# A change to a kernel

A Trainium2 kernel in raw Bass. Each change is traced through the code before it is run; then its result is given, and at the end why.

## The inputs

From the reference program:

~~~python
kernel_name = 'mk_gnn_preln_d4_gnn_r64_9f0d3f'
~~~

The reference program's inputs, by name, type and shape:

~~~text
x: float32 [50000, 128]
src: int32 [25000]
dst: int32 [25000]
edge_attr_16: float32 [25000, 16]
L0_gnn_Ws: float32 [5, 128, 128]
L0_gnn_Wes: float32 [5, 16, 128]
L0_gnn_a_srcs: float32 [5, 128]
L0_gnn_a_dsts: float32 [5, 128]
L0_gnn_a_edges: float32 [5, 128]
L0_gnn_biases: float32 [5, 128]
L0_gnn_mid_ws: float32 [3, 128, 128]
L1_gnn_W: float32 [128, 128]
L1_gnn_b_lin: float32 [128]
L1_gnn_alpha: float32 [1, 4, 64]
L1_gnn_bias: float32 [128]
L2_gnn_nbr_w: float32 [128, 128]
L2_gnn_self_w: float32 [128, 128]
L2_gnn_b: float32 [128]
L3_gnn_Ws0: float32 [128, 256]
L3_gnn_Wn0: float32 [128, 256]
L3_gnn_b0: float32 [256]
L3_gnn_Ws1: float32 [256, 256]
L3_gnn_Wn1: float32 [256, 256]
L3_gnn_b1: float32 [256]
L3_gnn_Ws2: float32 [256, 128]
L3_gnn_Wn2: float32 [256, 128]
L3_gnn_b2: float32 [128]
~~~

## The kernel

This version passes the check below. Parts that the changes do not touch are left out, as marked.

~~~python
import math
from contextlib import ExitStack
import concourse.bass as bass
from concourse import mybir
F32 = mybir.dt.float32
I32 = mybir.dt.int32
U8 = mybir.dt.uint8
ACT = mybir.ActivationFunctionType
ALU = mybir.AluOpType
AX = mybir.AxisListType.X
P = 128
D = 128
MAC = 512
K4 = MAC // P
# ... lines 15 to 18 left out
class Signals:
    SOFT = ("slot", "put", "x_in", "ns_zero", "soft")
    kept = []
    def __init__(self, nc, tag):
        self.nc, self.tag, self.stack, self.named, self.taken = nc, tag, ExitStack(), {}, 0
# ... lines 24 to 31 left out
    def end(self):
        if self.taken:
            first = min(s.num for s in self.kept)
            self.nc.gpsimd.dma_reset(range(first, first + len(self.kept)))
        for s in self.named.values():
            self.nc.gpsimd.sem_clear(s)
        self.nc.all_engine_barrier()
        self.stack.close()
def node_rows(t, g, n):
    if isinstance(g, int):
        r = min(g * MAC, n - MAC)
        return t[r:r + MAC, :].rearrange("(p k) f -> p k f", k=K4)
    v = t[0:n // MAC * MAC, :].rearrange("(g p k) f -> g p k f", p=P, k=K4)
    return v[bass.ds(g, 1)].rearrange("a p k f -> p (a k) f")
def edge_rows(t, m):
    v = t.rearrange("(m k p) f -> m p k f", p=P, k=K4)
    return v[m] if isinstance(m, int) else v[bass.ds(m, 1)].rearrange("a p k f -> p (a k) f")
def chunk(t, m, w):
    return t[:, m * w:(m + 1) * w] if isinstance(m, int) else t[:, bass.ds(m * w, w)]
class Dims:
    def __init__(self, n, e):
        self.N, self.E = n, e
        self.NM = -(-n // MAC)
        self.NM += self.NM % 2
        self.NP = self.NM * MAC
        self.EM = -(-e // MAC)
        self.ET, self.EP, self.QP = 4 * self.EM, MAC * self.EM, 2 * self.EM
        self.U = 7 if self.EM % 7 == 0 else 1
        assert n >= (self.NM - 1) * MAC and self.QP <= P
# ... lines 61 to 66 left out
def prepare_edges(nc, c, src, dst, ea):
    d, S = c.d, Signals(nc, "edges")
    QP, ET, E, NP = d.QP, d.ET, d.E, d.NP
# ... lines 70 to 72 left out
        def sb(name, shape, dt=F32):
            return st.enter_context(nc.sbuf_tensor(f"{S.tag}_{name}", shape, dt))
# ... lines 75 to 83 left out
        block = st.enter_context(nc.Block())
# ... lines 85 to 128 left out
            v.tensor_copy(dR[:], di[:]).then_inc(S("rows"), 1)
# ... lines 130 to 141 left out
            v.tensor_scalar(c.last[:, 255:256], dR[:, 255:256], nf[:], None, ALU.not_equal).then_inc(S("last"), 1)
# ... lines 143 to 188 left out
def prepare_tiles(nc, c):
    d, S = c.d, Signals(nc, "tiles")
    with ExitStack() as st:
        def sb(name, shape, dt=F32):
            return st.enter_context(nc.sbuf_tensor(f"{S.tag}_{name}", shape, dt))
# ... lines 194 to 200 left out
        block = st.enter_context(nc.Block())
# ... lines 202 to 205 left out
        def _(sp):
            def load(m, pars):
                for b in pars:
                    g = m + b
                    sp.wait_ge(S("bfree"), g + 1)
                    sp.sem_inc(S("sp_pass"), 1)
                    sp.dma_start(db[b][:], bcast(c.dstRow, g)).then_inc(S(f"d_in{b}"), 16)
                    sp.dma_start(sbc[b][:], bcast(c.srcRow, g)).then_inc(S(f"s_in{b}"), 16)
            pairs(sp, d.EM, load)
        @block.scalar
        def _(act):
            def store(m, pars):
                for b in pars:
                    g = m + b
                    act.wait_ge(S("sf_done"), g + 1)
                    act.dma_start(chunk(c.SF, g, 2 * MAC), sf[b][:]).then_inc(S(f"sf_out{b}"), 16)
                    act.wait_ge(S(f"sf_out{b}"), (g - b) * 8 + 16)
                    act.sem_inc(S("sf_free"), 1)
            pairs(act, d.EM, store)
        @block.vector
        def _(v):
# ... lines 227 to 229 left out
            def tiles(m, pars):
                for b in pars:
# ... lines 232 to 236 left out
                    for k in range(K4):
                        col = slice(k * P, (k + 1) * P)
                        v.tensor_scalar(sf[b][:, col], db[b][:, col], c.dstF[:, bass.ds(g * 4 + k, 1)], None, ALU.is_equal)
                        before = db[b][:, k * P - 1:k * P] if k else tail[1 - b][:]
# ... lines 241 to 266 left out
        def _(pool):
            pool.iota(spareI[:], pattern=[[1, 1]], base=d.NP, channel_multiplier=1).then_inc(S("spare"), 1)
    S.end()
def prepare_weights(nc, c, w):
    d, S = c.d, Signals(nc, "weights")
    QP, EL_ROWS = d.QP, 256
    qf, rem = d.E // 256, d.E % 256
    with ExitStack() as st:
        def sb(name, shape, dt=F32):
            return st.enter_context(nc.sbuf_tensor(f"{S.tag}_{name}", shape, dt))
# ... lines 277 to 288 left out
        mid = sb("mid", [P, 3, D])
        ps = st.enter_context(nc.psum_tensor("w_ps", [P, 512], F32))
        psv = st.enter_context(nc.psum_tensor("v_ps", [P, 5, 16], F32))
        block = st.enter_context(nc.Block())
# ... lines 293 to 318 left out
        def _(sp):
            for dst, src in loads:
                sp.dma_start(dst, src).then_inc(S("w_in"), 16)
            sp.wait_ge(S("ea_clear"), 1)
            ea = w["edge_attr_16"]
            sp.dma_start(eat[0:qf, :, :], ea[0:qf * 256, :].rearrange("(q j) f -> q j f", j=256)).then_inc(S("ea_in"), 16)
            if rem:
                sp.dma_start(eat[qf:qf + 1, 0:rem, :], ea[qf * 256:d.E, :].rearrange("(q j) f -> q j f", q=1)).then_inc(S("ea_in2"), 16)
        @block.gpsimd
        def _(pool):
# ... lines 329 to 332 left out
            for g in range(0, total, 64):
                n = min(64, total - g)
                pool.dma_start(c.NS.rearrange("(p a) f -> p a f", p=P)[:, g:g + n, :],
                               c.zero[:].rearrange("p (a f) -> p a f", a=1).broadcast_to([P, n, D])).then_inc(S("ns_zero"), 16)
            pool.wait_ge(S("ns_zero"), 16 * len(range(0, total, 64)))
        @block.vector
        def _(v):
            v.wait_ge(S("w_in"), 16 * len(loads))
            for l in range(5):
# ... lines 342 to 346 left out
                v.tensor_reduce(c.W0[:, l, D:D + 2], prod[:, 0:2, :], AX, ALU.add).then_inc(S("w0_ext"), 1)
            v.memset(c.W5[:, D:D + 8], 0.0)
            v.memset(c.blin[:, D:D + 8], 0.0).then_inc(S("ext_clear"), 1)
# ... lines 350 to 356 left out
            for i in range(3):
                beta = math.log(THETA / (i + 1) + 1.0)
                v.tensor_scalar(mid[:, i, :], mid[:, i, :], beta, None, ALU.mult).then_inc(S("beta_m"), 1)
                v.wait_ge(S("beta_m"), i + 1)
                v.scalar_tensor_tensor(out=c.M[:, i, :], in0=c.ident[:], scalar=1.0 - beta, in1=mid[:, i, :],
                                       op0=ALU.mult, op1=ALU.add).then_inc(S("mid"), 1)
# ... lines 363 to 367 left out
            v.tensor_copy(vbc[:], vcol[:].unsqueeze(2).broadcast_to([16, 5, P])).then_inc(S("vbc"), 1)
# ... lines 369 to 374 left out
            for l in range(5):
                if l:
                    v.wait_ge(S("el"), l)
                v.tensor_tensor(pe_prod[:], eat[:], vrow[:, l, :].unsqueeze(1).broadcast_to([P, 256, 16]), ALU.mult).then_inc(S("ea_prod"), 1)
# ... lines 379 to 381 left out
            v.tensor_scalar(c.bm[:], ps[:, 0:3], 1.0 - ALPHA, None, ALU.mult).then_inc(S("bm"), 1)
        @block.tensor
        def _(pe):
            pe.wait_ge(S("mid"), 3)
# ... lines 386 to 394 left out
class Norm:
    def __init__(self, st, nc, S, name, par):
        def sb(n, shape):
            return [st.enter_context(nc.sbuf_tensor(f"{S.tag}_{name}_{n}{i}", shape, F32)) for i in range(par)]
        self.S, self.name = S, name
        self.st, self.mv, self.ve = sb("st", [P, K4, 6]), sb("mv", [P, K4, 2]), sb("ve", [P, K4])
        self.sd, self.rs, self.nm = sb("sd", [P, K4]), sb("rs", [P, K4]), sb("nm", [P, K4])
    def stats(self, v, b, g, x):
        S, n = self.S, self.name
# ... lines 404 to 407 left out
        S, n = self.S, self.name
# ... lines 409 to 414 left out
        S, n = self.S, self.name
# ... lines 416 to 418 left out
        S, n = self.S, self.name
# ... lines 420 to 422 left out
        S, n = self.S, self.name
        v.wait_ge(S(n + "_sd"), g + 1)
        v.reciprocal(self.rs[b][:], self.sd[b][:]).then_inc(S(n + "_rs"), 1)
    def shift(self, v, b, g):
        S, n = self.S, self.name
        v.wait_ge(S(n + "_rs"), g + 1)
        v.scalar_tensor_tensor(out=self.nm[b][:], in0=self.mv[b][:, :, 0], scalar=-1.0, in1=self.rs[b][:],
                               op0=ALU.mult, op1=ALU.mult).then_inc(S(n + "_nm"), 1)
    def vector(self, v, gb, x):
        for g, b in gb:
            self.stats(v, b, g, x[b])
        for step in (self.moments, self.variance, self.recip, self.shift):
            for g, b in gb:
                step(v, b, g)
    def apply(self, act, b, g, out, x, done):
        S, n = self.S, self.name
        act.wait_ge(S(n + "_nm"), g + 1)
        for k in range(K4):
            last = act.activation(out[:, k, :], x[:, k, :], ACT.Relu, bias=self.nm[b][:, k:k + 1], scale=self.rs[b][:, k:k + 1])
        last.then_inc(done, 1)
def turn(pe, out, src, ident, done):
    for k in range(K4):
        last = pe.transpose(out[:, k * P:(k + 1) * P], src[:, k, :], ident)
    last.then_inc(done, 1)
def turn_back(pe, out, src, ident, done):
    for k in range(K4):
        last = pe.transpose(out[:, k, :], src[:, k * P:(k + 1) * P], ident)
    last.then_inc(done, 1)
def rows_of(pe, out, hT, w, done):
# ... lines 452 to 527 stand in the diff
                for l in (1, 2, 3):
                    for g, b in gb:
                        v.wait_ge(S(f"hp{l}"), g + 1)
                        v.wait_ge(S("x0s"), g + 1)
                        v.scalar_tensor_tensor(out=t[b][:], in0=hp[l][b][:, :, 0:D], scalar=1.0 - ALPHA, in1=x0s[b][:],
                                               op0=ALU.mult, op1=ALU.add).then_inc(S(f"t{l}"), 1)
                    for g, b in gb:
                        v.wait_ge(S(f"z{l}"), g + 1)
                        v.scalar_tensor_tensor(out=tT[b][:], in0=z[b][:], scalar=0.01, in1=z[b][:],
# ... lines 537 to 632 stand in the diff
        self.c, self.S = c, S
        self.low = st.enter_context(nc.sbuf_tensor(f"{S.tag}_low", [4, c.d.QP + 1], F32))
        self.zero = st.enter_context(nc.sbuf_tensor(f"{S.tag}_zero", [4, c.d.QP + 1], F32))
        self.back = st.enter_context(nc.sbuf_tensor(f"{S.tag}_back", [4, c.d.QP + 1], F32))
        self.psE = st.enter_context(nc.psum_tensor(f"{S.tag}_psE", [P, 512], F32))
        self.psC = st.enter_context(nc.psum_tensor(f"{S.tag}_psC", [P, 512], F32))
    def start(self, v):
        S = self.S
        v.memset(self.low[:], -BIG)
        v.memset(self.zero[:], 0.0)
        v.memset(self.back[:], 0.0).then_inc(S("edges_set"), 1)
        v.wait_ge(S("edges_set"), 1)
    def parts(self, kind):
        c, q = self.c, self.c.d.QP
        if kind == "sum":
            return c.contF, c.wholeF, c.runF, self.zero, 0.0, ALU.mult, ALU.add
        if kind == "max":
            return c.negF, c.negWholeF, c.negRunF, self.low, -BIG, ALU.add, ALU.max
        return c.contB, c.wholeB, c.runB, self.back, 0.0, ALU.mult, ALU.add
    def vector(self, v, name, kind, heads, out, vals):
        S, q = self.S, self.c.d.QP
# ... lines 654 to 672 left out
    def tensor(self, pe, name, kind, heads, out):
        S, q, c = self.S, self.c.d.QP, self.c
# ... lines 675 to 677 left out
        pe.transpose(self.psE[0:heads, 0:q], out[0:q, 0:heads, edge], c.ident[0:q, 0:q]).then_inc(S(name + "_end"), 1)
        pe.wait_ge(S(name + "_c"), 1)
        carried = ends[0:heads, 1:q + 1] if kind == "spread" else ends[0:heads, 0:q]
        pe.transpose(self.psC[0:q, 0:heads], carried, c.ident[0:heads, 0:heads]).then_inc(S(name + "_carry"), 1)
def edge_degrees(nc, c):
    d, S = c.d, Signals(nc, "degrees")
    q = d.QP
    with ExitStack() as st:
        def sb(name, h=1):
            return st.enter_context(nc.sbuf_tensor(f"{S.tag}_{name}", [P, h, 256], F32))
# ... lines 688 to 691 left out
        block = st.enter_context(nc.Block())
# ... lines 693 to 711 left out
        def _(pe):
# ... lines 713 to 717 left out
            for j in range(2):
                last = pe.transpose(ps[:, j, 0:q], inv[0:q, 0, j * P:(j + 1) * P], c.ident[0:q, 0:q])
            last.then_inc(S("inv_cols"), 1)
    S.end()
class Gather:
    def __init__(self, st, nc, c, S, width, dt=F32):
        self.c, self.S, self.U = c, S, c.d.U
        self.ring = [st.enter_context(nc.sbuf_tensor(f"{S.tag}_ring{j}", [P, K4, width], dt)) for j in range(self.U)]
        self.ix = [st.enter_context(nc.sbuf_tensor(f"{S.tag}_ix{j}", [P, K4], I32)) for j in range(self.U)]
    def rows(self, pool, table, idx):
        S, U = self.S, self.U
        pool.sem_inc(S("ring_free"), U)
        with pool.Fori(0, self.c.d.EM // U) as i:
            for j in range(U):
                m = i * U + j
                pool.wait_ge(S("ring_free"), m + 1)
                pool.sem_inc(S("pool_pass"), 1)
                pool.tensor_copy(self.ix[j][:], chunk(idx, m, K4)).then_inc(S("ix"), 1)
                pool.wait_ge(S("ix"), m + 1)
                pool.sem_inc(S("pool_pass"), 1)
                for k in range(K4):
                    pool.indirect_dma_start(out=self.ring[j][:, k, :], out_offset=None, in_=table,
                                            in_offset=bass.IndirectOffsetOnAxis(ap=self.ix[j][:, k:k + 1], axis=0)
                                            ).then_inc(S(f"slot{j}"), 16)
    def each(self, eng, use):
        with eng.Fori(0, self.c.d.EM // self.U) as i:
# ... lines 744 to 796 stand in the diff
        g = Gather(st, nc, c, S, table.shape[1])
        block = st.enter_context(nc.Block())
        @block.gpsimd
        def _(pool):
            g.rows(pool, table, c.idxD)
        @block.sync
        def _(sp):
            def store(m, j):
                sp.sem_inc(S("sp_pass"), 1)
                sp.dma_start(edge_rows(target, m), g.ring[j][:]).then_inc(S(f"out{j}"), 16)
            g.each(sp, store)
        @block.vector
        def _(v):
            def use(m, j):
                if scores:
                    v.tensor_copy(chunk(c.SL, m, K4), g.ring[j][:, :, D])
                    v.tensor_copy(chunk(c.SD, m, K4), g.ring[j][:, :, D + 1]).then_inc(S("cols"), 1)
                    v.wait_ge(S("cols"), m + 1)
            with v.Fori(0, d.EM // d.U) as i:
                for j in range(d.U):
                    v.wait_ge(S(f"slot{j}"), i * 64 + 64)
                    use(i * d.U + j, j)
                    v.wait_ge(S(f"out{j}"), i * 16 + 16)
                    v.sem_inc(S("ring_free"), 1)
# ... lines 821 to 830 stand in the diff
    with ExitStack() as st:
        g = Gather(st, nc, c, S, c.TW[l])
        block = st.enter_context(nc.Block())
        @block.gpsimd
        def _(pool):
            g.rows(pool, c.HP[l], c.idxS)
        @block.scalar
        def _(act):
            g.each(act, lambda m, j: act.activation(chunk(c.G, m, MAC).rearrange("p (k f) -> p k f", k=K4),
                                                    g.ring[j][:, :, 0:D], ACT.Copy).then_inc(S("g_copied"), 1))
        @block.vector
        def _(v):
            def use(m, j):
                v.tensor_copy(chunk(c.SS, m, K4 * H).rearrange("p (k h) -> p k h", h=H),
                              g.ring[j][:, :, D:D + H]).then_inc(S("s_copied"), 1)
                v.wait_ge(S("s_copied"), m + 1)
                v.wait_ge(S("g_copied"), m + 1)
                v.sem_inc(S("ring_free"), 1)
            g.each(v, use)
    S.end()
def attention(nc, c, l):
    d, S = c.d, Signals(nc, f"att{l}")
    H = 4 if l == 5 else 1
    q = d.QP
    with ExitStack() as st:
        def sb(name):
            return st.enter_context(nc.sbuf_tensor(f"{S.tag}_{name}", [P, H, 256], F32))
        s, sf, u, y, z = sb("s"), sb("sf"), sb("u"), sb("y"), sb("z")
        runs = Runs(st, nc, c, S)
        psS, psD, psL = (st.enter_context(nc.psum_tensor(f"{S.tag}_ps{n}", [P, H * 2, P], F32)) for n in "SDL")
        if H == 1:
            pad = st.enter_context(nc.psum_tensor(f"{S.tag}_pad", [P, 2, P], F32))
        block = st.enter_context(nc.Block())
# ... lines 864 to 888 left out
        def _(act):
            act.wait_ge(S("s_less"), 1)
            act.activation(s[0:q], s[0:q], ACT.Exp).then_inc(S("exp"), 1)
            act.wait_ge(S("sf_less"), 1)
            act.activation(sf[0:q], sf[0:q], ACT.Exp).then_inc(S("exp"), 1)
# ... lines 894 to 932 left out
def gat_messages(nc, c, l):
    d, S = c.d, Signals(nc, f"msg{l}")
    H = 4 if l == 5 else 1
    TW = c.TW[l]
    with ExitStack() as st:
        def two(name, shape, dt=F32):
            return [st.enter_context(nc.sbuf_tensor(f"{S.tag}_{name}{i}", shape, dt)) for i in range(2)]
        def bank(name, shape):
            return [st.enter_context(nc.psum_tensor(f"{S.tag}_{name}{i}", shape, F32)) for i in range(2)]
# ... lines 942 to 946 left out
        rows = two("rows", [P, K4, D + 8])
        ix = two("ix", [P, K4], I32)
        scrap = two("scrap", [P, 1])
        psA, psM, psR = bank("psA", [P, MAC]), bank("psM", [P, MAC]), bank("psR", [P, K4, 256])
        ln = Norm(st, nc, S, "ln", 2) if l == 4 else None
        block = st.enter_context(nc.Block())
# ... lines 953 to 956 left out
        def k4(t):
            return t[:].rearrange("p (k f) -> p k f", k=K4)
        @block.sync
        def _(sp):
            def load(m, pars):
# ... lines 962 to 964 left out
                    sp.sem_inc(S("sp_pass"), 1)
# ... lines 966 to 975 left out
        def _(pool):
            def body(m, pars):
# ... lines 978 to 984 left out
                if l == 5:
                    for b in pars:
# ... lines 987 to 989 left out
                        pool.sem_inc(S("pool_pass"), 1)
                        pool.tensor_copy(ix[b][:], chunk(c.canonI, g, K4)).then_inc(S("ix"), 1)
                        pool.wait_ge(S("ix"), g + 1)
                        pool.sem_inc(S("pool_pass"), 1)
                        for k in range(K4):
                            pool.indirect_dma_start(out=c.X2, out_offset=bass.IndirectOffsetOnAxis(ap=ix[b][:, k:k + 1], axis=0),
                                                    in_=mix[b][:, k * P:(k + 1) * P], in_offset=None, bounds_check=d.N - 1,
                                                    oob_is_err=False).then_inc(S(f"put{b}"), 16)
# ... lines 998 to 1005 left out
        def _(v):
# ... lines 1007 to 1009 left out
            def body(m, pars):
# ... lines 1011 to 1018 left out
                for b in pars:
                    g = m + b
                    v.wait_ge(S("msg"), g + 3)
                    for k in range(K4):
                        v.wait_ge(S(f"agg{(k - 1) % 4}"), g + 1)
                        before = agg[b][:, k * P - 1:k * P] if k else agg[1 - b][:, MAC - 1:MAC]
# ... lines 1025 to 1027 left out
                for b in pars:
# ... lines 1029 to 1031 left out
                        v.tensor_scalar(hT[b][:], agg[b][:], c.b0col[:], None, ALU.add).then_inc(S("x0"), 1)
                        v.wait_ge(S("x0"), g + 3)
                        v.wait_ge(S(f"x0_out{b}"), (g - b) * 8 + 16)
                        v.tensor_scalar(mix[b][:], hT[b][:], ALPHA, None, ALU.mult).then_inc(S("x0s"), 1)
# ... lines 1036 to 1039 left out
                    else:
                        v.wait_ge(S("turned"), g + 1)
                        bias = c.b4row if l == 4 else c.b5row
# ... lines 1043 to 1126 left out
        def _(pe):
            pe.sem_inc(S("msg"), 2)
            def body(m, pars):
# ... lines 1130 to 1141 left out
                if l == 0:
                    ready, base = "x0", 3
                elif l < 4:
# ... lines 1145 to 1148 left out
                    ready, base = "hT", 1
                else:
# ... lines 1151 to 1159 left out
                    ready, base = "hT", 1
# ... lines 1161 to 1167 left out
def sum_by_source(nc, c):
    d, S = c.d, Signals(nc, "bysrc")
    with ExitStack() as st:
        def two(name, shape, dt=F32):
            return [st.enter_context(nc.sbuf_tensor(f"{S.tag}_{name}{i}", shape, dt)) for i in range(2)]
        x, r, rows = two("x", [P, K4, D]), two("r", [P, K4, D]), two("rows", [P, K4, D])
# ... lines 1174 to 1178 left out
        block = st.enter_context(nc.Block())
        @block.gpsimd
        def _(pool):
            def gathers(g, b):
                pool.wait_ge(S("r"), g + 1)
                pool.sem_inc(S("pool_pass"), 1)
                pool.tensor_copy(gix[b][:], chunk(c.idxD, g, K4)).then_inc(S("gix"), 1)
                pool.wait_ge(S("gix"), g + 1)
                pool.sem_inc(S("pool_pass"), 1)
                for k in range(K4):
                    pool.indirect_dma_start(out=x[b][:, k, :], out_offset=None, in_=c.X2,
                                            in_offset=bass.IndirectOffsetOnAxis(ap=gix[b][:, k:k + 1], axis=0)
                                            ).then_inc(S(f"slot{b}"), 16)
            def adds(g, b):
                pool.wait_ge(S("summed"), g + 1)
                pool.wait_ge(S("put"), g * 64 + 16)
                pool.sem_inc(S("pool_pass"), 1)
                pool.tensor_copy(pix[b][:], chunk(c.accI, g, K4)).then_inc(S("pix"), 1)
                pool.wait_ge(S("pix"), g + 1)
                for k in range(K4):
                    pool.wait_ge(S("put"), g * 64 + k * 16 + 16)
                    pool.sem_inc(S("pool_pass"), 1)
                    pool.indirect_dma_start(out=c.NS, out_offset=bass.IndirectOffsetOnAxis(ap=pix[b][:, k:k + 1], axis=0),
                                            in_=rows[b][:, k, :], in_offset=None, bounds_check=d.NP + P - 1,
                                            oob_is_err=True, compute_op=ALU.add).then_inc(S("put"), 16)
# ... lines 1204 to 1212 left out
        def _(sp):
            def body(m, pars):
                for b in pars:
                    g = m + b
                    sp.wait_ge(S("same"), g + 1)
                    sp.sem_inc(S("sp_pass"), 1)
                    sp.dma_start(sbc[b][:], chunk(c.srcRow.rearrange("(a e) -> a e", a=1), g, MAC).broadcast_to([P, MAC])).then_inc(S(f"s_in{b}"), 16)
            pairs(sp, d.EM, body)
# ... lines 1221 to 1254 left out
            pe.sem_inc(S("rows_free"), 2)
# ... lines 1256 to 1269 left out
                    pe.sem_inc(S("rows_free"), 1)
# ... lines 1271 to 1273 left out
def nodes_sage(nc, c, out):
    d, S = c.d, Signals(nc, "sagen")
    N, NM = d.N, d.NM
    with ExitStack() as st:
        def two(name, shape, dt=F32):
            return [st.enter_context(nc.sbuf_tensor(f"{S.tag}_{name}{i}", shape, dt)) for i in range(2)]
        xin, xk, ns, r, th = two("xin", [P, K4, D]), two("xk", [P, K4, D]), two("ns", [P, K4, D]), two("r", [P, K4, D]), two("th", [P, K4, D])
        nsT, rT, nb = two("nsT", [P, MAC]), two("rT", [P, MAC]), two("nb", [P, K4, D])
# ... lines 1282 to 1284 left out
        ln0, ln1 = Norm(st, nc, S, "ln0", 2), Norm(st, nc, S, "ln1", 2)
        def bank(name):
            return [st.enter_context(nc.psum_tensor(f"{S.tag}_{name}{i}", [P, MAC], F32)) for i in range(2)]
        psT, psW, psO = bank("psT"), bank("psW"), [bank("psOa"), bank("psOb")]
        block = st.enter_context(nc.Block())
        def k4(t):
            return t[:].rearrange("p (k f) -> p k f", k=K4)
        def macros(eng, body):
            if NM // 2 - 1:
                with eng.Fori(0, NM // 2 - 1) as i:
                    body(i * 2, ((i * 2, 0), (i * 2 + 1, 1)))
            body(NM - 2, ((NM - 2, 0), (NM - 1, 1)))
        @block.gpsimd
        def _(pool):
            pool.sem_inc(S("xin_free"), 2)
# ... lines 1300 to 1303 left out
                    pool.sem_inc(S("pool_pass"), 1)
# ... lines 1305 to 1309 left out
                    pool.sem_inc(S("pool_pass"), 1)
                    pool.tensor_copy(xk[b][:], xin[b][:]).then_inc(S("xk"), 1)
                    pool.wait_ge(S("xk"), g + 1)
                    pool.sem_inc(S("xin_free"), 1)
# ... lines 1314 to 1325 left out
                        sp.sem_inc(S("sp_pass"), 1)
# ... lines 1327 to 1329 left out
                    sp.sem_inc(S("rows_free"), 1)
# ... lines 1331 to 1369 left out
            act.sem_inc(S("rows_free"), 2)
            def copies(gb, out_, src, ready, done):
                for g, b in gb:
                    act.wait_ge(S(ready), g + 1)
                    act.activation(out_[b][:], src[b][:], ACT.Copy).then_inc(S(done), 1)
# ... lines 1375 to 1447 left out
    d, S = c.d, Signals(nc, f"sage{s}")
    FI, FO = (1, 2, 2)[s], (2, 2, 1)[s]
    table = (c.R3, c.H[0], c.H[1])[s]
    with ExitStack() as st:
        def two(name, shape, dt=F32):
            return [st.enter_context(nc.sbuf_tensor(f"{S.tag}_{name}{i}", shape, dt)) for i in range(2)]
        def bank(name):
            return [st.enter_context(nc.psum_tensor(f"{S.tag}_{name}{i}", [P, MAC], F32)) for i in range(2)]
        ring, gw = two("ring", [P, K4, FI * D]), two("gw", [P, K4, FI * D])
# ... lines 1457 to 1460 left out
        hd, xd = two("hd", [P, K4, D]), two("xd", [P, K4, D])
        new = [two(f"new{o}_", [P, MAC]) for o in range(FO)]
        rows = two("rows", [P, K4, FO * D])
        scrap = two("scrap", [P, 1])
        psA, psO = [bank("psA0"), bank("psA1")], [bank("psO0"), bank("psO1")]
        block = st.enter_context(nc.Block())
        n_in = 16 * (2 if s == 0 else 3 if s == 1 else 4)
        stores = [f"new_out{o}_" for o in range(FO)] + ["rows_out"] if s < 2 else []
        def k4(t):
            return t[:].rearrange("p (k f) -> p k f", k=K4)
# ... lines 1471 to 1476 left out
                    pool.sem_inc(S("pool_pass"), 1)
                    pool.tensor_copy(gix[b][:], chunk(c.idxS, g, K4)).then_inc(S("gix"), 1)
                    pool.wait_ge(S("gix"), g + 1)
                    pool.sem_inc(S("pool_pass"), 1)
# ... lines 1481 to 1489 left out
                    pool.sem_inc(S("pool_pass"), 1)
                    pool.tensor_copy(six[b][:], chunk(c.canonI, g, K4)).then_inc(S("six"), 1)
                    pool.wait_ge(S("six"), g + 1)
                    pool.sem_inc(S("pool_pass"), 1)
# ... lines 1494 to 1519 left out
                    sp.sem_inc(S("sp_pass"), 1)
# ... lines 1521 to 1659 left out
    rows = d.N + d.EP
    c.TW = [D + 2] * 5 + [D + 8]
    with ExitStack() as st:
        def sb(name, shape, dt=F32):
            return st.enter_context(nc.sbuf_tensor(name, shape, dt))
        def dram(name, shape, dt=F32):
            return nc.dram_tensor(name, shape, dt).ap()
        c.HP = [dram(f"hp_table{l}", (rows, c.TW[l])) for l in range(6)]
        c.X2 = out if stop < 4 else dram("x2_table", (d.N, D))
# ... lines 1669 to 1671 left out
        c.POS = dram("slot_table", (d.NP, 1), I32)
        c.dstRow, c.srcRow = dram("dst_row", (d.EP,)), dram("src_row", (d.EP,))
        c.SF = dram("same_dst_tiles", (P, d.EM * 2 * MAC), U8)
        c.XD = dram("x_of_dst", (d.EP, D))
        c.X0T = dram("x0_of_dst_T", (P, d.EP))
        c.HT = [dram("h1_of_dst_T", (2 * P, d.EP)), dram("h2_of_dst_T", (2 * P, d.EP))]
        c.ident, c.upper, c.zero = sb("ident", [P, P]), sb("upper", [P, P]), sb("zero", [P, D])
        c.contF, c.contB, c.negF = sb("contF", [P, 4, 256]), sb("contB", [P, 4, 256]), sb("negF", [P, 4, 256])
        c.runF, c.runB, c.negRunF = sb("runF", [P, 256]), sb("runB", [P, 256]), sb("negRunF", [P, 256])
        c.last, c.negLast = sb("last", [P, 256]), sb("negLast", [P, 256])
# ... lines 1682 to 1684 left out
        c.canonI, c.idxD, c.idxS, c.accI, c.slotI = (sb(n, [P, d.ET], I32) for n in ("canonI", "idxD", "idxS", "accI", "slotI"))
        c.SS, c.SD, c.SL, c.AL, c.AF = (sb(n, [P, d.ET * 4]) for n in ("score_src", "score_dst", "score_self", "alpha", "alpha_self"))
        c.W0, c.W5, c.M = sb("W0", [P, 5, D + 2]), sb("W5", [P, D + 8]), sb("M", [P, 3, D])
        c.b0row, c.b4row, c.b5row, c.blin = sb("b0row", [P, D]), sb("b4row", [P, D]), sb("b5row", [P, D]), sb("blin", [P, D + 8])
        c.b0col, c.bm = sb("b0col", [P, 1]), sb("bm", [P, 3])
# ... lines 1690 to 1694 left out
        Signals.kept = [st.enter_context(nc.semaphore(f"soft_dma{i}")) for i in range(12)]
# ... lines 1696 to 1730 left out
~~~

## The check

Each version is built for the chip and then run in the instruction-level simulator with its race detector on. The run must end, and the outputs must be finite and agree with the reference within bounds. A version can fail by a data race, a semaphore race, a deadlock, NaN or inf, wrong values, a read of memory that it has not written, or a refusal by the build. The simulator fills memory that was never written with NaN and refuses most reads of bytes that still belong to an earlier tile.

## Change 1, to the kernel above

~~~diff
--- before.py
+++ after.py
@@ -452,76 +452,175 @@
     for k in range(K4):
         last = pe.matmul(out[:, k, 0:w.shape[1]], hT[:, k * P:(k + 1) * P], w, start=True, stop=True)
     last.then_inc(done, 1)
+FLY = 4
+def node_groups(eng, nm, body):
+    full = (nm - 2) // FLY
+    rest = list(range(full * FLY, nm))
+    if full:
+        with eng.Fori(0, full) as i:
+            body([(i * FLY + b, b) for b in range(FLY)])
+    body([(g, b) for b, g in enumerate(rest)])
+def node_groups_ahead(eng, nm, body):
+    full = (nm - 2) // FLY
+    rest = [(g, b) for b, g in enumerate(range(full * FLY, nm))]
+    if full > 1:
+        with eng.Fori(0, full - 1) as i:
+            body([(i * FLY + b, b) for b in range(FLY)], [(i * FLY + FLY + b, b) for b in range(FLY)])
+    if full:
+        body([((full - 1) * FLY + b, b) for b in range(FLY)], rest)
+    body(rest, [])
+def first_group(nm):
+    return [(b, b) for b in range(FLY if (nm - 2) // FLY else nm)]
+def store_rows(sp, S, nm, n, table, g, b, buf, stores):
+    if isinstance(g, int) and g == nm - 1:
+        before = (b - 1) % FLY
+        sp.wait_ge(S(f"st{before}"), ((g - 1 - before) // FLY) * stores * 16 + 16 * n)
+    sp.sem_inc(S("sp_pass"), 1)
+    sp.dma_start(table, buf).then_inc(S(f"st{b}"), 16)
+def pool_alone(pool, c, issue, take, settle):
+    U, n = c.d.U, c.d.EM // c.d.U
+    for j in range(U):
+        issue(j, j)
+    if n > 1:
+        with pool.Fori(1, n) as i:
+            for j in range(U):
+                take(i * U - U + j, j, i - 1)
+            for j in range(U):
+                settle(i * U - U + j, j, i - 1)
+                issue(i * U + j, j)
+    for j in range(U):
+        take((n - 1) * U + j, j, n - 1)
+    for j in range(U):
+        settle((n - 1) * U + j, j, n - 1)
+class PoolJobs:
+    def __init__(self, st, nc, c, S, width=D):
+        self.c, self.S = c, S
+        def sb(name, shape, dt):
+            return [st.enter_context(nc.sbuf_tensor(f"{S.tag}_{name}{j}", shape, dt)) for j in range(c.d.U)]
+        self.ix, self.val = sb("pj_ix", [P, K4], I32), sb("pj_val", [P, K4], I32)
+        self.got = sb("pj_got", [P, K4], I32)
+        self.ring = sb("pj_ring", [P, K4, width], F32)
+        self.base, self.ixs = [0] * c.d.U, 0
+    def gate(self, pool):
+        pool.sem_inc(self.S("pool_pass"), 1)
+    def stage(self, pool, out_in, m):
+        S, n = self.S, len(out_in)
+        for out, src in out_in:
+            pool.tensor_copy(out[:], chunk(src, m, K4)).then_inc(S("pj_ix"), 1)
+        pool.wait_ge(S("pj_ix"), m * n + n + self.ixs)
+        self.gate(pool)
+    def landed(self, pool, j, r, each):
+        pool.wait_ge(self.S(f"slot{j}"), r * each + each + self.base[j])
+        self.gate(pool)
+    def finish(self, copies, each):
+        U, n = self.c.d.U, self.c.d.EM // self.c.d.U
+        self.ixs += copies * self.c.d.EM
+        for j in range(U):
+            self.base[j] += n * each
+    def slots_out(self, pool):
+        c, S, d = self.c, self.S, self.c.d
+        def issue(m, j):
+            self.stage(pool, ((self.ix[j], c.canonI), (self.val[j], c.slotI)), m)
+            for k in range(K4):
+                pool.indirect_dma_start(out=c.POS, out_offset=bass.IndirectOffsetOnAxis(ap=self.ix[j][:, k:k + 1], axis=0),
+                                        in_=self.val[j][:, k:k + 1], in_offset=None, bounds_check=d.N - 1,
+                                        oob_is_err=False).then_inc(S(f"slot{j}"), 16)
+        pool_alone(pool, c, issue, lambda m, j, r: None, lambda m, j, r: self.landed(pool, j, r, 64))
+        self.finish(2, 64)
+    def slots_in(self, pool, tmp):
+        c, S = self.c, self.S
+        def issue(m, j):
+            self.stage(pool, ((self.ix[j], c.idxS),), m)
+            for k in range(K4):
+                pool.indirect_dma_start(out=self.got[j][:, k:k + 1], out_offset=None, in_=c.POS,
+                                        in_offset=bass.IndirectOffsetOnAxis(ap=self.ix[j][:, k:k + 1], axis=0)
+                                        ).then_inc(S(f"slot{j}"), 16)
+        def take(m, j, r):
+            self.landed(pool, j, r, 64)
+            pool.tensor_copy(chunk(tmp, m, K4), self.got[j][:]).then_inc(S("pj_taken"), 1)
+        def settle(m, j, r):
+            pool.wait_ge(S("pj_taken"), m + 1)
+            self.gate(pool)
+        pool_alone(pool, c, issue, take, settle)
+        self.finish(1, 64)
+        pool.tensor_copy(c.idxS[:], tmp[:]).then_inc(S("pj_slots"), 1)
+        pool.wait_ge(S("pj_slots"), 1)
+        self.gate(pool)
+    def dst_rows(self, pool, table, target):
+        c, S = self.c, self.S
+        def issue(m, j):
+            self.stage(pool, ((self.ix[j], c.idxD),), m)
+            for k in range(K4):
+                pool.indirect_dma_start(out=self.ring[j][:, k, :], out_offset=None, in_=table,
+                                        in_offset=bass.IndirectOffsetOnAxis(ap=self.ix[j][:, k:k + 1], axis=0)
+                                        ).then_inc(S(f"slot{j}"), 16)
+        def take(m, j, r):
+            pool.wait_ge(S(f"slot{j}"), r * 80 + 64 + self.base[j])
+            self.gate(pool)
+            pool.dma_start(edge_rows(target, m), self.ring[j][:]).then_inc(S(f"slot{j}"), 16)
+        pool_alone(pool, c, issue, take, lambda m, j, r: self.landed(pool, j, r, 80))
+        self.finish(1, 80)
 def nodes_gat(nc, c, x):
     d, S = c.d, Signals(nc, "gatn")
     N, NM = d.N, d.NM
     with ExitStack() as st:
-        def two(name, shape, dt=F32):
-            return [st.enter_context(nc.sbuf_tensor(f"{S.tag}_{name}{i}", shape, dt)) for i in range(2)]
-        xin, xk, r = two("xin", [P, K4, D]), two("xk", [P, K4, D]), two("r", [P, K4, D])
-        x0, x0s, t = two("x0", [P, K4, D]), two("x0s", [P, K4, D]), two("t", [P, K4, D])
-        rT, tT, z = two("rT", [P, MAC]), two("tT", [P, MAC]), two("z", [P, MAC])
-        hp = [two(f"hp{l}_", [P, K4, c.TW[l]]) for l in range(6)]
-        x1, x1b, x2 = two("x1", [P, K4, D]), two("x1b", [P, K4, D]), two("x2", [P, K4, D])
-        ln0, ln1 = Norm(st, nc, S, "ln0", 2), Norm(st, nc, S, "ln1", 2)
-        psR = [st.enter_context(nc.psum_tensor(f"{S.tag}_psR{i}", [P, K4, 256], F32)) for i in range(2)]
-        psT = [st.enter_context(nc.psum_tensor(f"{S.tag}_psT{i}", [P, MAC], F32)) for i in range(2)]
-        psM = [st.enter_context(nc.psum_tensor(f"{S.tag}_psM{i}", [P, MAC], F32)) for i in range(2)]
+        def each(name, shape, dt=F32):
+            return [st.enter_context(nc.sbuf_tensor(f"{S.tag}_{name}{i}", shape, dt)) for i in range(FLY)]
+        xin, r, x0, x0s = each("xin", [P, K4, D]), each("r", [P, K4, D]), each("x0", [P, K4, D]), each("x0s", [P, K4, D])
+        rT, tT, z = each("rT", [P, MAC]), each("tT", [P, MAC]), each("z", [P, MAC])
+        hp = [each(f"hp{l}_", [P, K4, c.TW[l]]) for l in range(6)]
+        x1, x2 = each("x1", [P, K4, D]), each("x2", [P, K4, D])
+        t = x0
+        tmp = st.enter_context(nc.sbuf_tensor(f"{S.tag}_tmp", [P, d.ET], I32))
+        jobs = PoolJobs(st, nc, c, S)
+        ln0, ln1 = Norm(st, nc, S, "ln0", FLY), Norm(st, nc, S, "ln1", FLY)
+        psR = [st.enter_context(nc.psum_tensor(f"{S.tag}_psR{i}", [P, MAC], F32)) for i in range(FLY)]
+        psT = [st.enter_context(nc.psum_tensor(f"{S.tag}_psT{i}", [P, MAC], F32)) for i in range(FLY)]
         block = st.enter_context(nc.Block())
-        def macros(eng, body):
-            pairs_n = NM // 2 - 1
-            if pairs_n:
-                with eng.Fori(0, pairs_n) as i:
-                    body(i * 2)
-            body(NM - 2)
+        def k4(q):
+            return q[:].rearrange("p (k f) -> p k f", k=K4)
+        def ext(q, n):
+            return q[:, 0:K4 * n].rearrange("p (k f) -> p k f", k=K4)
+        def row(t_, n=D):
+            return t_[:].unsqueeze(1).broadcast_to([P, K4, n])
         @block.gpsimd
         def _(pool):
-            def body(m):
-                for g, b in ((m, 0), (m + 1, 1)):
-                    pool.wait_ge(S("xin_free"), g + 1)
-                    pool.sem_inc(S("pool_pass"), 1)
-                    pool.dma_start(xin[b][:], node_rows(x, g, N)).then_inc(S(f"x_in{b}"), 16)
-                for g, b in ((m, 0), (m + 1, 1)):
-                    pool.wait_ge(S("r"), g + 1)
-                    pool.wait_ge(S("xk_free"), g + 1)
-                    pool.sem_inc(S("pool_pass"), 1)
-                    pool.tensor_copy(xk[b][:], xin[b][:]).then_inc(S("xk"), 1)
-                    pool.wait_ge(S("xk"), g + 1)
-                    pool.sem_inc(S("xin_free"), 1)
-            pool.sem_inc(S("xin_free"), 2)
-            macros(pool, body)
+            jobs.slots_out(pool)
+            jobs.slots_in(pool, tmp)
+            jobs.dst_rows(pool, x, c.XD)
         @block.sync
         def _(sp):
-            def body(m):
+            def load(gb):
+                for g, b in gb:
+                    sp.wait_ge(S("x1"), g + 1)
+                    sp.sem_inc(S("sp_pass"), 1)
+                    sp.dma_start(xin[b][:], node_rows(x, g, N)).then_inc(S(f"x{b}"), 16)
+            def body(gb, ahead):
                 for l in range(6):
-                    for g, b in ((m, 0), (m + 1, 1)):
+                    if l == 5:
+                        load(ahead)
+                    for g, b in gb:
                         sp.wait_ge(S(f"hp{l}"), g + 1)
-                        if isinstance(g, int) and g == NM - 1:
-                            sp.wait_ge(S("st0"), ((NM - 1) // 2) * 112 + 16 * (l + 1))
-                        sp.sem_inc(S("sp_pass"), 1)
-                        sp.dma_start(node_rows(c.HP[l][0:N, :], g, N), hp[l][b][:]).then_inc(S(f"st{b}"), 16)
-                for g, b in ((m, 0), (m + 1, 1)):
+                        store_rows(sp, S, NM, l + 1, node_rows(c.HP[l][0:N, :], g, N), g, b, hp[l][b][:], 7)
+                for g, b in gb:
                     sp.wait_ge(S("x2"), g + 1)
-                    if isinstance(g, int) and g == NM - 1:
-                        sp.wait_ge(S("st0"), ((NM - 1) // 2) * 112 + 112)
-                    sp.sem_inc(S("sp_pass"), 1)
-                    sp.dma_start(node_rows(c.X2[0:N, :], g, N), x2[b][:]).then_inc(S(f"st{b}"), 16)
-                for g, b in ((m, 0), (m + 1, 1)):
-                    sp.wait_ge(S(f"st{b}"), (g - b) * 56 + 112)
+                    store_rows(sp, S, NM, 7, node_rows(c.X2[0:N, :], g, N), g, b, x2[b][:], 7)
+                for g, b in gb:
+                    sp.wait_ge(S(f"st{b}"), (g - b) * (112 // FLY) + 112)
                     sp.sem_inc(S("rows_free"), 1)
-            macros(sp, body)
+            load(first_group(NM))
+            node_groups_ahead(sp, NM, body)
         @block.vector
         def _(v):
-            v.sem_inc(S("xk_free"), 2)
-            v.sem_inc(S("psR_free"), 2)
-            def body(m):
-                gb = ((m, 0), (m + 1, 1))
-                for g, b in gb:
-                    v.wait_ge(S(f"x_in{b}"), (g - b) * 8 + 16)
+            v.sem_inc(S("x1"), FLY)
+            v.sem_inc(S("hp5_free"), FLY)
+            def body(gb):
+                for g, b in gb:
+                    v.wait_ge(S(f"x{b}"), (g - b) * (16 // FLY) + 16)
                 ln0.vector(v, gb, xin)
                 for g, b in gb:
                     v.wait_ge(S("hp0"), g + 1)
-                    v.tensor_tensor(x0[b][:], hp[0][b][:, :, 0:D], c.b0row[:].unsqueeze(1).broadcast_to([P, K4, D]), ALU.add).then_inc(S("x0"), 1)
+                    v.tensor_tensor(x0[b][:], hp[0][b][:, :, 0:D], row(c.b0row), ALU.add).then_inc(S("x0"), 1)
                 for g, b in gb:
                     v.wait_ge(S("x0"), g + 1)
                     v.tensor_scalar(x0s[b][:], x0[b][:], ALPHA, None, ALU.mult).then_inc(S("x0s"), 1)
@@ -537,96 +636,92 @@
                                                op0=ALU.mult, op1=ALU.max).then_inc(S(f"h{l}"), 1)
                 for g, b in gb:
                     v.wait_ge(S("hp4"), g + 1)
-                    v.tensor_tensor(x1[b][:], hp[4][b][:, :, 0:D], c.b4row[:].unsqueeze(1).broadcast_to([P, K4, D]), ALU.add).then_inc(S("x1a"), 1)
+                    v.tensor_tensor(x1[b][:], hp[4][b][:, :, 0:D], row(c.b4row), ALU.add).then_inc(S("x1a"), 1)
                 for g, b in gb:
                     v.wait_ge(S("x1a"), g + 1)
-                    v.wait_ge(S("xk"), g + 1)
-                    v.tensor_tensor(x1[b][:], x1[b][:], xk[b][:], ALU.add).then_inc(S("x1"), 1)
-                for g, b in gb:
-                    v.wait_ge(S("x1"), g + 1)
-                    v.sem_inc(S("xk_free"), 1)
+                    v.tensor_tensor(x1[b][:], x1[b][:], xin[b][:], ALU.add).then_inc(S("x1"), 1)
+                for g, b in gb:
+                    v.wait_ge(S("x1"), g + 1 + FLY)
                 ln1.vector(v, gb, x1)
                 for g, b in gb:
-                    v.tensor_tensor(x1b[b][:], x1[b][:], c.b5row[:].unsqueeze(1).broadcast_to([P, K4, D]), ALU.add).then_inc(S("x1b"), 1)
-                for g, b in gb:
                     v.wait_ge(S("rows5"), g + 1)
-                    v.wait_ge(S("rows_free"), g + 1)
-                    v.tensor_tensor(hp[5][b][:], psR[b][:, :, 0:D + 8], c.blin[:].unsqueeze(1).broadcast_to([P, K4, D + 8]), ALU.add).then_inc(S("hp5"), 1)
+                    v.tensor_tensor(hp[5][b][:, :, 0:D], k4(psR[b]), row(c.blin[:, 0:D]), ALU.add)
+                    v.tensor_tensor(hp[5][b][:, :, D:D + 8], ext(psT[b], 8), c.blin[:, D:D + 8].unsqueeze(1).broadcast_to([P, K4, 8]),
+                                    ALU.add).then_inc(S("hp5"), 1)
                 for g, b in gb:
                     v.wait_ge(S("hp5"), g + 1)
-                    v.sem_inc(S("psR_free"), 1)
-                    v.wait_ge(S("x1b"), g + 1)
-                    v.tensor_tensor(x2[b][:], hp[5][b][:, :, 0:D], x1b[b][:], ALU.add).then_inc(S("x2"), 1)
-            macros(v, body)
+                    v.sem_inc(S("hp5_free"), 1)
+                    v.tensor_tensor(x2[b][:], hp[5][b][:, :, 0:D], row(c.b5row), ALU.add).then_inc(S("x2a"), 1)
+                for g, b in gb:
+                    v.wait_ge(S("x2a"), g + 1)
+                    v.tensor_tensor(x2[b][:], x2[b][:], x1[b][:], ALU.add).then_inc(S("x2"), 1)
+            node_groups(v, NM, body)
         @block.scalar
         def _(act):
-            act.sem_inc(S("rows_free"), 2)
+            act.sem_inc(S("rows_free"), FLY)
             def copies(gb, out, src, ready, done):
                 for g, b in gb:
                     act.wait_ge(S(ready), g + 1)
-                    act.activation(out[b], src[b], ACT.Copy).then_inc(S(done), 1)
-            def body(m):
-                gb = ((m, 0), (m + 1, 1))
+                    act.activation(out[b][:], src[b][:], ACT.Copy).then_inc(S(done), 1)
+            def row_copies(gb, l):
+                for g, b in gb:
+                    act.wait_ge(S(f"rows{l}"), g + 1)
+                    act.activation(hp[l][b][:, :, 0:D], k4(psR[b]), ACT.Copy)
+                    act.activation(hp[l][b][:, :, D:D + 2], ext(psT[b], 2), ACT.Copy).then_inc(S(f"hp{l}"), 1)
+            def body(gb):
                 for g, b in gb:
                     ln0.root(act, b, g)
                 for g, b in gb:
                     ln0.apply(act, b, g, r[b], xin[b], S("r"))
-                copies(gb, [q[:] for q in rT], [q[:] for q in psT], "rTp", "rT")
+                copies(gb, rT, psT, "rTp", "rT")
                 for g, b in gb:
                     act.wait_ge(S("rows_free"), g + 1)
                 for l in range(4):
-                    copies(gb, [q[:] for q in hp[l]], [q[:, :, 0:D + 2] for q in psR], f"rows{l}", f"hp{l}")
+                    row_copies(gb, l)
                     if l == 0:
-                        copies(gb, [q[:] for q in rT], [q[:] for q in psT], "x0Tp", "x0T")
+                        copies(gb, rT, psT, "x0Tp", "x0T")
                     else:
-                        copies(gb, [q[:] for q in rT], [q[:] for q in psT], f"tTp{l}", f"tT{l}")
+                        copies(gb, rT, psT, f"tTp{l}", f"tT{l}")
                         for g, b in gb:
                             act.wait_ge(S(f"mid{l}"), g + 1)
-                            act.activation(z[b][:], psM[b][:], ACT.Identity, bias=c.bm[:, l - 1:l]).then_inc(S(f"z{l}"), 1)
-                copies(gb, [q[:] for q in hp[4]], [q[:, :, 0:D + 2] for q in psR], "rows4", "hp4")
+                            act.activation(z[b][:], psR[b][:], ACT.Identity, bias=c.bm[:, l - 1:l]).then_inc(S(f"z{l}"), 1)
+                row_copies(gb, 4)
                 for g, b in gb:
                     ln1.root(act, b, g)
                 for g, b in gb:
                     ln1.apply(act, b, g, r[b], x1[b], S("r1"))
-                copies(gb, [q[:] for q in rT], [q[:] for q in psT], "r1Tp", "r1T")
-            macros(act, body)
+                copies(gb, rT, psT, "r1Tp", "r1T")
+            node_groups(act, NM, body)
         @block.tensor
         def _(pe):
-            def body(m):
-                gb = ((m, 0), (m + 1, 1))
+            def project(gb, ready, src, w, n, done):
+                for g, b in gb:
+                    pe.wait_ge(S(ready), g + 1)
+                    for k in range(K4):
+                        pe.matmul(k4(psR[b])[:, k, :], src[b][:, k * P:(k + 1) * P], w[:, 0:D], start=True, stop=True)
+                        last = pe.matmul(ext(psT[b], n)[:, k, :], src[b][:, k * P:(k + 1) * P], w[:, D:D + n], start=True, stop=True)
+                    last.then_inc(S(done), 1)
+            def turns(gb, ready, src, done):
+                for g, b in gb:
+                    pe.wait_ge(S(ready), g + 1)
+                    turn(pe, psT[b], src[b], c.ident[:], S(done))
+            def body(gb):
                 for g, b in gb:
                     pe.wait_ge(S("r"), g + 1)
+                    pe.wait_ge(S("hp5_free"), g + 1)
                     turn(pe, psT[b], r[b], c.ident[:], S("rTp"))
-                for g, b in gb:
-                    pe.wait_ge(S("rT"), g + 1)
-                    pe.wait_ge(S("psR_free"), g + 1)
-                    rows_of(pe, psR[b], rT[b], c.W0[:, 0, :], S("rows0"))
-                for g, b in gb:
-                    pe.wait_ge(S("x0"), g + 1)
-                    turn(pe, psT[b], x0[b], c.ident[:], S("x0Tp"))
+                project(gb, "rT", rT, c.W0[:, 0, :], 2, "rows0")
+                turns(gb, "x0", x0, "x0Tp")
                 for l in (1, 2, 3):
-                    for g, b in gb:
-                        pe.wait_ge(S("x0T" if l == 1 else f"h{l - 1}"), g + 1)
-                        pe.wait_ge(S(f"hp{l - 1}"), g + 1)
-                        rows_of(pe, psR[b], rT[b] if l == 1 else tT[b], c.W0[:, l, :], S(f"rows{l}"))
-                    for g, b in gb:
-                        pe.wait_ge(S(f"t{l}"), g + 1)
-                        turn(pe, psT[b], t[b], c.ident[:], S(f"tTp{l}"))
+                    project(gb, "x0T" if l == 1 else f"h{l - 1}", rT if l == 1 else tT, c.W0[:, l, :], 2, f"rows{l}")
+                    turns(gb, f"t{l}", t, f"tTp{l}")
                     for g, b in gb:
                         pe.wait_ge(S(f"tT{l}"), g + 1)
-                        pe.matmul(psM[b][:], c.M[:, l - 1, :], rT[b][:], start=True, stop=True).then_inc(S(f"mid{l}"), 1)
-                for g, b in gb:
-                    pe.wait_ge(S("h3"), g + 1)
-                    pe.wait_ge(S("hp3"), g + 1)
-                    rows_of(pe, psR[b], tT[b], c.W0[:, 4, :], S("rows4"))
-                for g, b in gb:
-                    pe.wait_ge(S("r1"), g + 1)
-                    turn(pe, psT[b], r[b], c.ident[:], S("r1Tp"))
-                for g, b in gb:
-                    pe.wait_ge(S("r1T"), g + 1)
-                    pe.wait_ge(S("hp4"), g + 1)
-                    rows_of(pe, psR[b], rT[b], c.W5[:], S("rows5"))
-            macros(pe, body)
+                        pe.matmul(psR[b][:], c.M[:, l - 1, :], rT[b][:], start=True, stop=True).then_inc(S(f"mid{l}"), 1)
+                project(gb, "h3", tT, c.W0[:, 4, :], 2, "rows4")
+                turns(gb, "r1", r, "r1Tp")
+                project(gb, "r1T", rT, c.W5[:], 8, "rows5")
+            node_groups(pe, NM, body)
     S.end()
 class Runs:
     def __init__(self, st, nc, c, S):
@@ -744,53 +839,6 @@
             for j in range(self.U):
                 eng.wait_ge(self.S(f"slot{j}"), i * 64 + 64)
                 use(i * self.U + j, j)
-def scatter_slots(nc, c):
-    d, S = c.d, Signals(nc, "slots")
-    U = d.U
-    with ExitStack() as st:
-        ix = [st.enter_context(nc.sbuf_tensor(f"{S.tag}_ix{j}", [P, K4], I32)) for j in range(U)]
-        val = [st.enter_context(nc.sbuf_tensor(f"{S.tag}_val{j}", [P, K4], I32)) for j in range(U)]
-        block = st.enter_context(nc.Block())
-        @block.vector
-        def _(v):
-            v.sem_inc(S("free"), U)
-            with v.Fori(0, d.EM // U) as i:
-                for j in range(U):
-                    v.wait_ge(S(f"put{j}"), i * 64 + 64)
-                    v.sem_inc(S("free"), 1)
-        @block.gpsimd
-        def _(pool):
-            with pool.Fori(0, d.EM // U) as i:
-                for j in range(U):
-                    m = i * U + j
-                    pool.wait_ge(S("free"), m + 1)
-                    pool.sem_inc(S("pool_pass"), 1)
-                    pool.tensor_copy(ix[j][:], chunk(c.canonI, m, K4)).then_inc(S("ix"), 1)
-                    pool.tensor_copy(val[j][:], chunk(c.slotI, m, K4)).then_inc(S("ix"), 1)
-                    pool.wait_ge(S("ix"), m * 2 + 2)
-                    pool.sem_inc(S("pool_pass"), 1)
-                    for k in range(K4):
-                        pool.indirect_dma_start(out=c.POS, out_offset=bass.IndirectOffsetOnAxis(ap=ix[j][:, k:k + 1], axis=0),
-                                                in_=val[j][:, k:k + 1], in_offset=None, bounds_check=d.N - 1,
-                                                oob_is_err=False).then_inc(S(f"put{j}"), 16)
-    S.end()
-def gather_slots(nc, c):
-    d, S = c.d, Signals(nc, "slotg")
-    with ExitStack() as st:
-        g = Gather(st, nc, c, S, 1, I32)
-        tmp = st.enter_context(nc.sbuf_tensor(f"{S.tag}_tmp", [P, d.ET], I32))
-        block = st.enter_context(nc.Block())
-        @block.gpsimd
-        def _(pool):
-            g.rows(pool, c.POS, c.idxS)
-        @block.vector
-        def _(v):
-            def use(m, j):
-                v.tensor_copy(chunk(tmp, m, K4), g.ring[j][:, :, 0]).then_inc(S("ring_free"), 1)
-            g.each(v, use)
-            v.wait_ge(S("ring_free"), d.EM + d.U)
-            v.tensor_copy(c.idxS[:], tmp[:]).then_inc(S("idx"), 1)
-    S.end()
 def rows_of_dst(nc, c, tag, table, target, scores=False):
     d, S = c.d, Signals(nc, tag)
     with ExitStack() as st:
@@ -821,10 +869,7 @@
     S.end()
 def edge_setup(nc, c, x):
     edge_degrees(nc, c)
-    scatter_slots(nc, c)
-    gather_slots(nc, c)
     rows_of_dst(nc, c, "hp0d", c.HP[0][0:c.d.N, :], c.HP[0][c.d.N:, :], scores=True)
-    rows_of_dst(nc, c, "xd", x, c.XD)
 def gather_sources(nc, c, l):
     d, S = c.d, Signals(nc, f"src{l}")
     H = 4 if l == 5 else 1
~~~

### Trace

1. Hunks in order.
 - Hunk 1 adds `FLY = 4`, `node_groups`, `node_groups_ahead`, `first_group`, `store_rows`, `pool_alone` and `PoolJobs`. The last uses semaphores `slot{j}`, `pj_ix`, `pj_taken`, `pj_slots` and ring buffers.
 - In the same hunk `nodes_gat` moves from two buffers to four, drops `xk`, `x1b` and `psM`, and sets `t = x0`. PSUM becomes `psR` x4 and `psT` x4. Input loads move to the sync queue and increment `S(f"x{b}")`.
 - Hunk 2 finishes `nodes_gat`: `hp5_free`, `x2a`, `row_copies`, `project`, `turns`.
 - Hunks 3 and 4 remove `scatter_slots`, `gather_slots` and the `xd` call.

2. PSUM room. `psR` and `psT` are [P, 512] F32, 2 KiB each, so 4 + 4 = 8 banks, exactly the 8 that exist. `k4(psR[b])` uses 4x128 columns. `ext(psT[b], 2)` uses columns 0 to 7, and `ext(psT[b], 8)` uses 0 to 31. Each matmul stays in one bank and nothing accumulates across matmuls, so cleared bits do no harm. This closes.

3. SBUF. The four-deep arrays take 32768 (`xin`, `r`, `x0`, `x0s`) + 24576 (`rT`, `tT`, `z`) + 5x8320 + 8704 (`hp`) + 16384 (`x1`, `x2`) = 124032 bytes. With U = 7 the pool ring adds 14336. Several persistent tensors depend on E or stand in left-out lines, so no total can be formed.

4. Pool jobs, run by hand. In `slots_out`, `stage` copies two tensors, so m = 0 waits `pj_ix` >= 2 and m = 1 waits 4. Four scatters give `slot0` 64, and `landed(0, r=0)` waits 64. The next issue on j = 0 follows that settle. After `finish`, `base[j]` = n*64 and `ixs` = 2*EM.
 `slots_in` then waits `pj_ix` >= m + 1 + 2*EM, and the slot wait is base + 64. The POS writes have all landed before its first gather, since the last settles precede it in pool order. `dst_rows` adds 64 + 16 = 80 per round: take waits 64, settle waits 80. The counts agree. Seven slot names fit the 12 kept semaphores. Pool buffers are separate from the node buffers, so this part closes.

5. Group loops. For NM = 10, `full` = 2 and rest = 8, 9. `node_groups` gives 0-3, 4-7, then 8, 9 on b = 0, 1. `node_groups_ahead` gives (0-3, ahead 4-7), (4-7, ahead 8, 9), (8, 9, none). Store wait at g = 4, b = 0: 4*28 + 112 = 224 = two rounds of 7*16. The last overlapping store at g = 9, b = 1 waits on `st0` for 2*112 + 16n. This agrees.

6. Names of the input loads. The sync queue runs
 `sp.dma_start(xin[b][:], ...).then_inc(S(f"x{b}"), 16)` with b = 0 to 3. The names are therefore "x0", "x1", "x2", "x3". The compute code uses `S("x0")` for the bias add, `S("x1")` for the residual add and its seed of FLY, and `S("x2")` for the final sum. Is a name one semaphore within a `Signals`? The call body is left out, but `self.named` is a dictionary by name and every producer/consumer pair in the kernel relies on equal names meeting. The removed code used `x_in{b}`, which did not collide. So three loads share a semaphore with three compute signals.

7. First trip with values. The vector engine runs `v.sem_inc(S("x1"), FLY)`: x1 = 4. Sync waits x1 >= 1 and issues load 0 onto x0. It then waits x1 >= 2 and issues load 1, which adds 16 to x1 itself. For load 2 it waits x1 >= 3, and for load 3 x1 >= 4, while load 1's increments are in flight on the same semaphore. The semaphore of those waits no longer has a single source.
 The vector engine then waits `S("x1")` >= (1-1)*4 + 16 = 16. The seed already gave 4, so 12 of the DMA's 16 increments are enough. The DMA page of the Trainium skill says only the full count means all data landed. By this wait alone `ln0.vector` could read `xin[1]` early. The same page asks for a dedicated semaphore that is 0 at first DMA use; x1 is 4.

8. Tensor engine in the first trip. `turns(gb, "x0", x0, "x0Tp")` waits S("x0") >= g + 1, which is 1, 2, 3, 4. Load 0 put x0 at 16 before `ln0` even began, so all four pass at once. The vector engine's `x0` adds, whose increments were meant to meet these waits, need `hp0` from the scalar engine and are unordered with them. The transposes may read `x0[b]` before it is written. They may also overwrite `psT[0]` while the scalar engine still reads `ext(psT[0], 2)` for hp0, because `x0` was the only link that carried the hp0 order to the tensor engine.

9. Vector engine, same place. `v.wait_ge(S("x0"), g + 1)` before `tensor_scalar(x0s...)` is also already met, so a same-engine read after write has lost its real wait.

10. Does the ahead load survive? At l == 5 sync waits `S("x1")` >= 5 for g = 4, but x1 is at least 20. The load into `xin[0]` can overtake `x1 + xin`. Second trip: `S("x0")` >= 32 is met from 20 with 12 of load 4's increments. No count falls short, so there is no hang: every collision adds too much.

11. The fused accesses `t = x0`: `t` is written after `x0s`, and the `x0` transpose is done by rows1 order through `hp1`. With correct signals that would hold; it is not the trouble. `project` for l = 1 follows `x0T`, copied after `hp0` in scalar order, so dropping the separate hp wait holds too.

12. Weighing. The name clash of `S(f"x{b}")` with `S("x0")`, `S("x1")`, `S("x2")` is certain on every schedule. Its earliest sign is at the semaphore: x1 receives both the vector seed and a DMA while sync and vector wait on it, and the x0 waits are met by the DMA instead of the adds. The data races on `x0`, `psT` and `xin` follow from those waits. A semaphore race is forecast, with a report as a data race the closest alternative.

Verdict before the run: it fails with a semaphore race (chance of passing: 3 in 100).

### Result

The version failed with a semaphore race.

~~~text
SemaphoreRace: DVE (I-2293) waits for semaphore $191 gatn_x1 >= 16, which can be met part-way through SP (I-1920) (incremented it to 20): on hardware the wait may pass before all of it has landed.
~~~

## Trying a fix

Steps 6 and 7 found this: the message's 20 is the vector seed of 4 plus the 16 of SP's load 1, and DVE's threshold of 16 can pass four increments early. Both `S(f"x{b}")` uses need a separate name, outside `Signals.SOFT` because the queue is sync.

~~~diff
--- before.py
+++ after.py
@@ -595,5 +595,5 @@
                     sp.wait_ge(S("x1"), g + 1)
                     sp.sem_inc(S("sp_pass"), 1)
-                    sp.dma_start(xin[b][:], node_rows(x, g, N)).then_inc(S(f"x{b}"), 16)
+                    sp.dma_start(xin[b][:], node_rows(x, g, N)).then_inc(S(f"ld{b}"), 16)
             def body(gb, ahead):
                 for l in range(6):
@@ -617,5 +617,5 @@
             def body(gb):
                 for g, b in gb:
-                    v.wait_ge(S(f"x{b}"), (g - b) * (16 // FLY) + 16)
+                    v.wait_ge(S(f"ld{b}"), (g - b) * (16 // FLY) + 16)
                 ln0.vector(v, gb, xin)
                 for g, b in gb:
~~~

Each `ld{b}` starts at 0 and gains 16 per load, matching waits of 16, 32 and 48. `x0`, `x1` and `x2` return to compute increments, so loads and transposes wait for real work. Four names replace one unshared name, a net three semaphores more, with no memory added. The recounted buffer reuse closes; left-out phase ordering around the moved Pool jobs remains the main risk of a hidden fault. Chance of passing: 87 in 100.

The patched version passed the check.

The run confirms that separate names for the loads close the semaphore race, and that no fault hidden behind it shows in the simulator; the patched version was not run on a chip. The patch cures the fault: both ends of the load change together, and the group loops, the ahead load and the Pool jobs stay. It adds no wait and gives up no overlap. The forecast's doubt about phase ordering rested on left-out lines.

## Why change 1 failed

The message reports a wait that can pass before all of a load has landed. The Trainium skill's page on DMA gives the rule: only the full 16 means that all data landed, and a DMA's semaphore must be 0 at first use. Before the change `x_in{b}` kept the loads apart from the compute signals. A chip would be open to harm too, since the transposes could read `x0[b]` before it is written.

The trace in hindsight. Steps 6 and 7 decided it. Recounted: 124032 and 14336 bytes, store wait 224, and `S("x0")` >= 32 reached from 20 by 12 increments all hold. Step 6 rested on the left-out `S` lookup, which the result settles. The further hazards of steps 8 to 10 (early `x0` transposes, `psT[0]` overwritten, the early load into `xin[0]`) were not named by the message; the patched version lacks them, because only compute steps and the seed of `x1` now raise `x0` and `x1`. Its pass also closes the doubt of step 3 about SBUF space.

To carry over. When a change builds semaphore names from a prefix and a buffer index, expand every name for every index and compare it with the fixed names in the same `Signals`. Where a DMA's semaphore is also seeded or incremented by compute, a wait whose threshold does not count those increments can pass before the full 16.
